# A change to a kernel

A Trainium2 kernel in raw Bass. Each change is traced through the code before it is run; then its result is given, and at the end why.

## The inputs

From the reference program:

~~~python
kernel_name = 'mk_adj_preln_d1_adj_r2_8ef8c2'
_drawn_inputs = setup_inputs
def setup_inputs(seed: int=0):
    np.random.seed(seed)
    _w = jnp.asarray
    def _rec_inputs():
        import jax
        import jax.numpy as jnp
        _gk = jax.random.key(seed)
        x = 7.22e-05 + 1 * jax.random.normal(jax.random.fold_in(_gk, 1), (32, 256, 128), jnp.float32)
        _a = jax.random.bernoulli(jax.random.fold_in(_gk, 2), 0.0078125, (32, 256, 256))
        _af = _a.astype(jnp.float32)
        adj = _af
        _nm = jnp.ones((32, 256), dtype=bool)
        nodemask = jnp.where(_nm, 1.0, 0.0).astype(jnp.float32)
        return (x, adj, nodemask)
    x, adj, nodemask = _rec_inputs()
    def _L0_gnn_setup():
        import jax, jax.numpy as jnp
        import numpy as np
        B, N, D, C, L = (64, 256, 128, 128, 5)
        EDGE_P = 0.02
        def _gru_cell(m, h, w_ih, w_hh, b_ih, b_hh):
            gi = m @ w_ih.T + b_ih
            gh = h @ w_hh.T + b_hh
            i_r, i_z, i_n = jnp.split(gi, 3, axis=-1)
            h_r, h_z, h_n = jnp.split(gh, 3, axis=-1)
            r = jax.nn.sigmoid(i_r + h_r)
            z = jax.nn.sigmoid(i_z + h_z)
            n = jnp.tanh(i_n + r * h_n)
            return (1.0 - z) * n + z * h
        key = jax.random.key(seed)
        ks = jax.random.split(key, 8)
        x = jax.random.normal(ks[0], (B, N, D), dtype=jnp.float32)
        adj = (jax.random.uniform(ks[1], (B, N, N)) < EDGE_P).astype(jnp.float32)
        mask = jnp.ones((B, N), dtype=jnp.float32)
        s = 1.0 / np.sqrt(C).astype(np.float32)
        weight = jax.random.uniform(ks[2], (L, C, C), minval=-s, maxval=s, dtype=jnp.float32)
        w_ih = jax.random.uniform(ks[3], (3 * C, C), minval=-s, maxval=s, dtype=jnp.float32)
        w_hh = jax.random.uniform(ks[4], (3 * C, C), minval=-s, maxval=s, dtype=jnp.float32)
        b_ih = jax.random.uniform(ks[5], (3 * C,), minval=-s, maxval=s, dtype=jnp.float32)
        b_hh = jax.random.uniform(ks[6], (3 * C,), minval=-s, maxval=s, dtype=jnp.float32)
        return dict(x=x, adj=adj, mask=mask, weight=weight, w_ih=w_ih, w_hh=w_hh, b_ih=b_ih, b_hh=b_hh)
    _L0_gnn_all = _L0_gnn_setup()
    _L0_gnn_in = {k: v for k, v in _L0_gnn_all.items() if k in ('weight', 'w_ih', 'w_hh', 'b_ih', 'b_hh')}
    del _L0_gnn_all
    return {'x': x, 'adj': adj, 'nodemask': nodemask, 'L0_gnn_weight': _L0_gnn_in['weight'], 'L0_gnn_w_ih': _L0_gnn_in['w_ih'], 'L0_gnn_w_hh': _L0_gnn_in['w_hh'], 'L0_gnn_b_ih': _L0_gnn_in['b_ih'], 'L0_gnn_b_hh': _L0_gnn_in['b_hh']}
def setup_inputs(seed=0):
    import zlib
    import numpy as np
    out = dict(_drawn_inputs(seed))
    spreads = {}
    factors = {}
    for name, (base, spread) in spreads.items():
        noise = np.random.default_rng([zlib.crc32(name.encode()), seed]).standard_normal(out[name].shape)
        drawn = base * np.exp(spread * noise) if base else spread * noise
        out[name] = jnp.asarray(drawn.astype(out[name].dtype))
    for name, factor in factors.items():
        out[name] = (out[name] * factor).astype(out[name].dtype)
    return out
~~~

## The kernel

This version passes the check below. Lines that stand in the diff are not repeated here, as marked.

~~~python
from contextlib import ExitStack
import concourse.bass as bass
from concourse import mybir
FP32 = mybir.dt.float32
FP16 = mybir.dt.float16
I32 = mybir.dt.int32
ALU = mybir.AluOpType
ACT = mybir.ActivationFunctionType
AX = mybir.AxisListType
B, N, D, L = 32, 256, 128, 5
G3 = 3 * D
PAIRS = B // 2
COLS = 2 * N
# ... lines 14 to 19 stand in the diff
S_A = 1.0 / 16.0
S_AGG = S_H * S_A
S_V = 2.0 ** 14
def gnn_program(nc, x, adj, nodemask, weight, w_ih, w_hh, b_ih, b_hh, out):
    x_v = x.rearrange("(t b) (k q) d -> t q (b k) d", b=2, q=128)
    adj_v = adj.rearrange("(t b) (k q) j -> t q (b k) j", b=2, q=128)
    out_v = out.rearrange("(t b) (k q) d -> t q (b k) d", b=2, q=128)
    mask_v = nodemask.rearrange("b (k q) -> (b k) q", q=128)
    ctx = ExitStack()
    with ctx:
        def sb(name, shape, dt):
            return ctx.enter_context(nc.sbuf_tensor(name, shape, dt))
        def pb(name, shape, dt=FP32):
            return ctx.enter_context(nc.psum_tensor(name, shape, dt))
        def sem(name):
            return ctx.enter_context(nc.semaphore(name))
# ... lines 36 to 42 stand in the diff
        ident = sb("ident", [128, 128], FP32)
        ident16 = sb("ident16", [128, 128], FP16)
        ones_row = sb("ones_row", [1, 128], FP32)
        minus_half = sb("minus_half", [128, CH], FP32)
        eps = sb("eps", [128, CH], FP32)
        rows = sb("rows", [70, 128], FP32)
        mask_t = sb("mask_t", [128, 2 * B], FP32)
        bias = sb("bias", [128, 6], FP32)
# ... lines 51 to 57 stand in the diff
        stats = [sb(f"stats{i}", [128, CH, 6], FP32) for i in range(2)]
        moments = [sb(f"moments{i}", [128, CH, 2], FP32) for i in range(2)]
        var_eps = [sb(f"var_eps{i}", [128, CH], FP32) for i in range(2)]
        rstd = [sb(f"rstd{i}", [128, CH], FP32) for i in range(2)]
        xn = [sb(f"xn{i}", [128, CH, D], FP32) for i in range(2)]
        agg = [sb(f"agg{i}", [128, 2, COLS], FP16) for i in range(2)]
        ru = [sb(f"ru{i}", [128, COLS], FP32) for i in range(2)]
# ... lines 65 to 77 stand in the diff
        y = [adj_in[i][:, 2:4, :].rearrange("p a c -> p (a c)") for i in range(2)]
        p_r = pb("p_r", [128, COLS])
        p_z = pb("p_z", [128, COLS])
# ... lines 81 to 93 stand in the diff
        s_ident = sem("ident_ready")
        s_ones = sem("ones_ready")
# ... lines 96 to 101 stand in the diff
        s_moments = sem("moments_ready")
        s_var = sem("var_eps_ready")
        s_rstd = sem("rstd_ready")
        s_xn = sem("xn_ready")
# ... lines 106 to 113 stand in the diff
        s_agglo = sem("agg_lo_ready")
        s_pr = sem("p_r_done")
        s_pz = sem("p_z_done")
        s_pin = sem("p_in_done")
        s_r = sem("r_ready")
        s_z = sem("z_ready")
        s_t = sem("t_ready")
        s_u = sem("u_ready")
        s_n = sem("n_ready")
        s_v = sem("v_own")
        s_zh = sem("zh_ready")
# ... lines 125 to 137 stand in the diff
            eng.wait_ge(s, count)
        def slot(s):
            return s % PAIRS if isinstance(s, int) else s & (PAIRS - 1)
# ... lines 141 to 156 stand in the diff
                for k in range(2):
                    step(i * 2 + k, LAST + 4 + k)
            for s in range(STEPS - 2, STEPS + 3):
                step(s, s)
        def first(k):
            return 0 <= k < PAIRS
        def inner(k):
            return 0 <= k < LAST
        def end(k):
            return LAST <= k < STEPS
        def real(k):
# ... lines 168 to 245 stand in the diff
                    wait(pe, s_ym, o)
                    for c in range(CH):
                        t = nc.tensor.transpose(p_x[:, c * 128:(c + 1) * 128],
# ... lines 249 to 279 stand in the diff
                    hi, lo = hT[:, slot(s), 0, :], hT[:, slot(s), 1, :]
                    ahi, alo = agg[k % 2][:, 0, :], agg[k % 2][:, 1, :]
                    def products(bank, gate, table, data, start, stop):
                        c = gate * D
                        nc.tensor.matmul(bank[:, :], table[:, 0, c:c + D], data[0], start=start, stop=False)
# ... lines 285 to 290 stand in the diff
                    products(p_r, 0, WT, (hi, lo), True, False)
                    wait(pe, s_agglo, s + 1)
                    products(p_r, 0, V, (ahi, alo), False, True).then_inc(s_pr, 1)
                    wait(pe, s_z, s)
                    products(p_z, 1, WT, (hi, lo), True, False)
                    products(p_z, 1, V, (ahi, alo), False, True).then_inc(s_pz, 1)
                    wait(pe, s_u, s)
                    products(p_in, 2, V, (ahi, alo), True, True).then_inc(s_pin, 1)
# ... lines 299 to 320 stand in the diff
                    nc.scalar.activation(hT[:, slot(o), 0, :], h[:, slot(o), :], ACT.Copy).then_inc(s_hi, 1)
# ... lines 322 to 333 stand in the diff
                if real(k + 1):
                    a = s + 1
# ... lines 336 to 349 stand in the diff
                    wait(act, s_pz, s + 1)
                    wait(act, s_hnew, s - 1)
                    nc.scalar.activation(z[k % 2][:, :], p_z[:, :], ACT.Sigmoid, bias=bias_z[:, :],
                                         scale=scales[:, 2:3]).then_inc(s_z, 1)
            run(act, step)
        @block.vector
        def _(dve):
            own = [0]
            def chained(ins):
# ... lines 359 to 436 stand in the diff
                if real(k - 1):
                    o, w = s - 1, (k - 1) % 2
                    wait(dve, s_n, o + 1)
                    nc.vector.scalar_tensor_tensor(n[w][:, :], z[w][:, :], 1.0, n[w][:, :],
                                                   ALU.subtract, ALU.mult).then_inc(s_v, 1)
                    wait(dve, s_v, o + 1)
                    wait(dve, s_zh, o + 1)
                    if end(k - 1):
                        wait(dve, s_ty, o - LAST - 1)
                        target = h_end[w]
                    else:
# ... lines 448 to 461 stand in the diff
                    nc.vector.tensor_tensor(agg[w][:, 1, :], p_agg[:, :], agg[w][:, 0, :], ALU.subtract
                                            ).then_inc(s_agglo, 1)
                if real(k):
                    if k == 0:
                        dve.wait_ge(s_bias, 2)
# ... lines 467 to 473 stand in the diff
            nc.gpsimd.memset(minus_half[:, :], -0.5)
            nc.gpsimd.memset(eps[:, :], EPS).then_inc(s_pool_own, 1)
            nc.gpsimd.memset(ident[:, :], 0.0).then_inc(s_pool_own, 1)
            pool.wait_ge(s_pool_own, 2)
            nc.gpsimd.affine_select(out=ident[:, :], in_=ident[:, :], compare_op=ALU.not_equal, fill=1.0, base=0,
                                    pattern=[[-1, 128]], channel_multiplier=1).then_inc(s_ident, 1)
# ... lines 480 to 487 stand in the diff
                    wait(pool, s_var, q + 1)
                    nc.gpsimd.tensor_tensor(rstd[w][:, :], var_eps[w][:, :], minus_half[:, :], ALU.pow
                                            ).then_inc(s_rstd, 1)
                if inner(k - 2):
                    o = s - 2
# ... lines 493 to 500 stand in the diff
                if end(k - 2):
                    o = s - 2 - LAST
                    w = k % 2
                    wait(pool, s_ym, o + 1)
                    nc.gpsimd.tensor_tensor(y[w], y[w], xs[:, slot(o), :, :].rearrange("p c d -> p (c d)"), ALU.add
                                            ).then_inc(s_y, 1)
                if real(k):
                    wait(pool, s_z, s + 1)
                    wait(pool, s_hnew, s - 1)
                    nc.gpsimd.tensor_tensor(zh[k % 2][:, :], z[k % 2][:, :], h[:, slot(s), :], ALU.mult
                                            ).then_inc(s_zh, 1)
            run(pool, step)
_INS = ["x", "adj", "nodemask", "L0_gnn_weight", "L0_gnn_w_ih", "L0_gnn_w_hh", "L0_gnn_b_ih", "L0_gnn_b_hh"]
def kernel(**inputs):
    import numpy as _np
    import concourse.bacc as _bacc
    from concourse import mybir as _mybir
    from concourse.bass_utils import run_bass_kernel_spmd as _run
    nc = _bacc.Bacc("TRN2", target_bir_lowering=False, num_devices=1)
    arrays, args = {}, []
    for name in _INS:
        a = _np.ascontiguousarray(inputs[name])
        arrays[f"in_{name}"] = a
        args.append(nc.dram_tensor(f"in_{name}", a.shape, _mybir.dt.from_np(a.dtype), kind="ExternalInput").ap())
    args.append(nc.dram_tensor("out_0", (B, N, D), FP32, kind="ExternalOutput").ap())
    gnn_program(nc, *args)
    return _run(nc, [arrays], core_ids=[0]).results[0]["out_0"]
~~~

## The check

Each version is built for the chip and then run in the instruction-level simulator with its race detector on. The run must end, and the outputs must be finite and agree with the reference within bounds. A version can fail by a data race, a semaphore race, a deadlock, NaN or inf, wrong values, a read of memory that it has not written, or a refusal by the build. The simulator fills memory that was never written with NaN and refuses most reads of bytes that still belong to an earlier tile. The race detector takes semaphore waits and drains, with what follows from them, as order. Queue order serves between TensorE's matmuls and transposes, except in the row-tile case below; on another engine it does not order a compute instruction's write after an earlier compute instruction's read, whatever the distance. It also counts as data races, when nothing orders them, two engines on one PSUM bank and 32-partition quadrant, reads included; two matmuls from different row tiles of one tiling mode into one bank and quadrant; and two Pool instructions in which different Q7 cores both read or both write the same 16 partitions, the cores being counted from each operand's start partition. A wait on an engine's compute instruction covers its earlier compute instructions. Most reads of SBUF or PSUM bytes last written under another tensor's name are refused, padding included.

## Change 1, to the kernel above

~~~diff
--- before.py
+++ after.py
@@ -14,6 +14,10 @@
 LOG_PAIRS = PAIRS.bit_length() - 1
 CH = COLS // 128
 STEPS = L * PAIRS
+PREP = 5
+RAW_PAIR = PREP + 3
+LOOP_END = (PAIRS - PREP) // 2 * 2
+X_GROUPS = [0, 2, PREP, PREP + 4, PAIRS]
 LAST = STEPS - PAIRS
 EPS = 1e-5
 S_H = 256.0
@@ -36,7 +40,7 @@
         xs = sb("xs", [128, PAIRS, CH, D], FP32)
         h = sb("h", [128, PAIRS, COLS], FP32)
         hT = sb("hT", [128, PAIRS, 2, COLS], FP16)
-        hN = sb("hN", [128, PAIRS, CH, 2, D], FP16)
+        hN = sb("hN", [128, PAIRS, 2, CH, D], FP16)
         A = sb("A", [128, PAIRS, CH, N], FP16)
         VT = sb("VT", [128, L, 2, G3], FP16)
         WT = sb("WT", [128, 2, G3], FP16)
@@ -51,7 +55,7 @@
         bias_r = sb("bias_r", [128, 1], FP32)
         bias_z = sb("bias_z", [128, 1], FP32)
         bias_hn = sb("bias_hn", [128, 1], FP32)
-        w_max = sb("w_max", [128, 2], FP32)
+        w_max = sb("w_max", [128, L + 2], FP32)
         top = sb("top", [1, 4], FP32)
         scales = sb("scales", [128, 3], FP32)
         adj_in = [sb(f"adj_in{i}", [128, CH, N], FP32) for i in range(2)]
@@ -65,13 +69,13 @@
         z = [sb(f"z{i}", [128, COLS], FP32) for i in range(2)]
         n = [sb(f"n{i}", [128, COLS], FP32) for i in range(2)]
         zh = [sb(f"zh{i}", [128, COLS], FP32) for i in range(2)]
-        raw = h[:, 8:PAIRS, :].rearrange("p a c -> p (a c)")
+        raw = h[:, RAW_PAIR:PAIRS, :].rearrange("p a c -> p (a c)")
         w_raw = raw[:, 0:640].rearrange("p (l e) -> p l e", l=L)
         ih_raw = raw[:, 640:1024].rearrange("p (g e) -> p g e", g=3)
         hh_raw = raw[:, 1024:1408].rearrange("p (g e) -> p g e", g=3)
         ihT = raw[:, 1408:1792]
         wlT = raw[:, 1792:2432].rearrange("p (l d) -> p l d", l=L)
-        raw2 = hT[:, 8:PAIRS, :, :].rearrange("p a t c -> p (a t c)").bitcast(FP32)
+        raw2 = hT[:, RAW_PAIR:PAIRS, :, :].rearrange("p a t c -> p (a t c)").bitcast(FP32)
         vf = raw2[:, 0:L * G3].rearrange("p (l f) -> p l f", l=L)
         wf = raw2[:, L * G3:(L + 1) * G3]
         h_end = [adj_in[i][:, 0:2, :].rearrange("p a c -> p (a c)") for i in range(2)]
@@ -81,13 +85,13 @@
         p_in = pb("p_in", [128, COLS])
         p_hn = pb("p_hn", [128, COLS])
         p_agg = pb("p_agg", [128, COLS])
-        p_tr = pb("p_tr", [128, CH, 2, D], FP16)
-        p_tp = pb("p_tp", [128, CH, 2, D], FP16)
         p_x = pb("p_x", [128, COLS])
-        v_banks = [p_r, p_z, p_in, p_agg, p_tr[:, :, :, :].rearrange("p c t d -> p (c t d)").bitcast(FP32)]
+        p_s0 = pb("p_s0", [128, COLS])
+        p_s1 = pb("p_s1", [128, COLS])
+        v_banks = [p_r, p_s0, p_agg, p_z, p_in]
         s_small_in = sem("small_in")
         s_w_in = [sem(f"w_in{i}") for i in range(3)]
-        s_x_in = [sem(f"x_in{i}") for i in range(2)]
+        s_x_in = [sem(f"x_in{i}") for i in range(4)]
         s_adj_in = [sem(f"adj_in_sem{i}") for i in range(2)]
         s_out = [sem(f"out_sent{i}") for i in range(2)]
         s_pool_own = sem("pool_own")
@@ -96,6 +100,7 @@
         s_dve_own = sem("dve_own")
         s_pe_setup = sem("pe_setup")
         s_setup_used = sem("setup_used")
+        s_whi = sem("weights_hi")
         s_weights = sem("weights_ready")
         s_bias = sem("bias_ready")
         s_stats_own = sem("stats_own")
@@ -106,8 +111,7 @@
         s_tx = sem("tx_done")
         s_h0hi = sem("h0_hi_ready")
         s_h0lo = sem("h0_lo_ready")
-        s_tp = sem("tp_done")
-        s_hn0 = sem("hn0_ready")
+        s_hn0 = [sem(f"hN0_ready{i}") for i in range(2)]
         s_a = sem("a_ready")
         s_agg = sem("agg_done")
         s_agghi = sem("agg_hi_ready")
@@ -125,13 +129,12 @@
         s_hnew = sem("h_new_ready")
         s_hi = sem("hi_ready")
         s_lo = sem("lo_ready")
-        s_tr = sem("tr_done")
-        s_hn = sem("hN_ready")
+        s_hn = [sem(f"hN_ready{i}") for i in range(2)]
         s_ty = sem("ty_done")
         s_ym = sem("y_masked")
         s_y = sem("y_ready")
         block = ctx.enter_context(nc.Block())
-        OWN_MAX, OWN_TOP, OWN_SCALES = 4, 9, 10
+        OWN_MAX, OWN_TOP = 4, 9
         def wait(eng, s, count):
             if isinstance(count, int) and count <= 0:
                 return
@@ -141,16 +144,16 @@
         def half(s):
             return s >> 1
         def run(eng, step):
-            for s in range(-4, 4):
+            for s in range(-PREP, 4):
                 step(s, s)
-            with eng.Fori(2, 6) as i:
+            with eng.Fori(2, LOOP_END // 2) as i:
                 for k in range(2):
                     step(i * 2 + k, 4 + k)
-            for s in range(12, 16):
+            for s in range(LOOP_END, PAIRS):
                 step(s, s)
-            with eng.Fori(8, LAST // 2) as i:
+            with eng.Fori(PAIRS // 2, LAST // 2) as i:
                 for k in range(2):
-                    step(i * 2 + k, 16 + k)
+                    step(i * 2 + k, PAIRS + k)
             for s in range(LAST, LAST + 4):
                 step(s, s)
             with eng.Fori(LAST // 2 + 2, STEPS // 2 - 1) as i:
@@ -168,78 +171,88 @@
             return 0 <= k < STEPS
         @block.sync
         def _(sp):
+            def load_x(g):
+                pairs = slice(X_GROUPS[g], X_GROUPS[g + 1])
+                sp.dma_start(xs[:, pairs, :, :].rearrange("q t c d -> q (t c) d"),
+                             x_v[pairs].rearrange("t q c d -> q (t c) d")
+                             ).then_inc(s_x_in[g], 16)
             sp.dma_start(ih_raw, w_ih.rearrange("(g f) e -> f g e", g=3)).then_inc(s_w_in[0], 16)
             sp.dma_start(w_raw, weight.rearrange("l d e -> d l e")).then_inc(s_w_in[2], 16)
-            sp.dma_start(hh_raw, w_hh.rearrange("(g f) e -> f g e", g=3)).then_inc(s_w_in[1], 16)
-            def load(q, k):
-                pair = nc.s_assert_within(q, 0, PAIRS - 1, skip_runtime_bounds_check_because="the loop ends there")
-                wait(sp, s_moments, q - 1)
-                sp.dma_start(xs[:, pair, :, :], x_v[pair]).then_inc(s_x_in[k % 2], 16)
-                wait(sp, s_a, q - 1)
-                sp.dma_start(adj_in[k % 2][:, :, :], adj_v[pair]).then_inc(s_adj_in[k % 2], 16)
-            for q in range(2):
-                load(q, q)
-            with sp.Fori(1, PAIRS // 2) as i:
-                for k in range(2):
-                    load(i * 2 + k, k)
-            def store(o, k):
-                pair = nc.s_assert_within(o, 0, PAIRS - 1, skip_runtime_bounds_check_because="the loop ends there")
-                wait(sp, s_y, o + 1)
-                sp.dma_start(out_v[pair], y[k % 2].rearrange("p (c d) -> p c d", c=CH)).then_inc(s_out[k % 2], 16)
-            with sp.Fori(0, PAIRS // 2) as i:
-                for k in range(2):
-                    store(i * 2 + k, k)
-            for k in range(2):
-                sp.wait_ge(s_out[k], 16 * (PAIRS // 2))
+            load_x(0)
+            def slot_of(s):
+                if isinstance(s, int):
+                    return slot(s)
+                return nc.s_assert_within(s - (s >> LOG_PAIRS) * PAIRS, 0, PAIRS - 1,
+                                          skip_runtime_bounds_check_because="it is s modulo PAIRS")
+            def pair_of(q):
+                return nc.s_assert_within(q, 0, PAIRS - 1, skip_runtime_bounds_check_because="the loops end there")
+            def step(s, k):
+                if k == -PREP + 1:
+                    load_x(1)
+                if k in (-2, 0):
+                    load_x(2 + (k == 0))
+                if first(k + PREP - 2):
+                    q, w = s + PREP - 2, (k + PREP - 2) % 2
+                    wait(sp, s_h0lo, q + 1)
+                    wait(sp, s_hn0[w], 16 * half(q))
+                    sp.dma_start_transpose(hN[:, pair_of(q), :, :, :].rearrange("p t c d -> p (t c) d"),
+                                           hT[:, pair_of(q), :, :].rearrange("p t c -> p (t c)")
+                                           ).then_inc(s_hn0[w], 16)
+                if inner(k - 2):
+                    o = s - 2
+                    wait(sp, s_lo, o + 1)
+                    wait(sp, s_hn[k % 2], 16 * half(o))
+                    sp.dma_start_transpose(hN[:, slot_of(o), :, :, :].rearrange("p t c d -> p (t c) d"),
+                                           hT[:, slot_of(o), :, :].rearrange("p t c -> p (t c)")
+                                           ).then_inc(s_hn[k % 2], 16)
+                if first(k + PREP + 1):
+                    q, w = s + PREP + 1, (k + PREP + 1) % 2
+                    wait(sp, s_a, q - 1)
+                    sp.dma_start(adj_in[w][:, :, :], adj_v[pair_of(q)]).then_inc(s_adj_in[w], 16)
+                if end(k - 2):
+                    o = s - 2 - LAST
+                    wait(sp, s_y, o + 1)
+                    sp.dma_start(out_v[pair_of(o)], y[k % 2].rearrange("p (c d) -> p c d", c=CH)
+                                 ).then_inc(s_out[k % 2], 16)
+            sp.dma_start(adj_in[0][:, :, :], adj_v[0]).then_inc(s_adj_in[0], 16)
+            run(sp, step)
+            for w in range(2):
+                sp.wait_ge(s_out[w], 16 * (PAIRS // 2))
         @block.tensor
         def _(pe):
-            pe.wait_ge(s_ident, 2)
-            pe.wait_ge(s_w_in[0], 16)
-            for g in range(3):
-                t = nc.tensor.transpose(p_r[:, g * D:(g + 1) * D], ih_raw[:, g, :], ident[:, :])
-            t.then_inc(s_pe_setup, 1)
-            pe.wait_ge(s_w_in[2], 16)
-            for l in range(L):
-                bank = p_z if l < 4 else p_in
-                c = (l % 4) * D
-                t = nc.tensor.transpose(bank[:, c:c + D], w_raw[:, l, :], ident[:, :])
-            t.then_inc(s_pe_setup, 1)
-            pe.wait_ge(s_w_in[1], 16)
-            for g in range(3):
-                t = nc.tensor.transpose(p_hn[:, g * D:(g + 1) * D], hh_raw[:, g, :], ident[:, :])
-            t.then_inc(s_pe_setup, 1)
-            pe.wait_ge(s_small_in, 48)
-            nc.tensor.transpose(p_x[:, 0:70], rows[:, :], ident[0:70, 0:70]).then_inc(s_pe_setup, 1)
-            pe.wait_ge(s_setup_used, 2)
-            for l in range(L):
-                nc.tensor.matmul(v_banks[l][:, 0:G3], wlT[:, l, :], ihT[:, :], start=True, stop=True
-                                 ).then_inc(s_pe_setup, 1)
-            pe.wait_ge(s_dve_own, OWN_MAX)
-            nc.tensor.transpose(p_hn[0:1, 384:512], w_max[:, 0:1], ident[:, :]).then_inc(s_pe_setup, 1)
-            pe.wait_ge(s_ones, 1)
-            pe.wait_ge(s_dve_own, OWN_TOP)
-            nc.tensor.matmul(p_hn[:, 384:387], ones_row[0:1, :], top[0:1, 0:3], start=True, stop=True
-                             ).then_inc(s_pe_setup, 1)
+            def setup(k):
+                if k == -PREP:
+                    pe.wait_ge(s_ident, 1)
+                    pe.wait_ge(s_w_in[0], 16)
+                    for g in range(3):
+                        t = nc.tensor.transpose(p_s0[:, g * D:(g + 1) * D], ih_raw[:, g, :], ident[:, :])
+                    t.then_inc(s_pe_setup, 1)
+                    pe.wait_ge(s_w_in[2], 16)
+                    for l in range(L):
+                        bank = p_z if l < 4 else p_in
+                        c = (l % 4) * D
+                        t = nc.tensor.transpose(bank[:, c:c + D], w_raw[:, l, :], ident[:, :])
+                    t.then_inc(s_pe_setup, 1)
+                    pe.wait_ge(s_w_in[1], 16)
+                    for g in range(3):
+                        t = nc.tensor.transpose(p_s1[:, g * D:(g + 1) * D], hh_raw[:, g, :], ident[:, :])
+                    t.then_inc(s_pe_setup, 1)
+                    pe.wait_ge(s_small_in, 48)
+                    nc.tensor.transpose(p_hn[:, 0:70], rows[:, :], ident[0:70, 0:70]).then_inc(s_pe_setup, 1)
+                    pe.wait_ge(s_setup_used, 2)
+                    for l in range(L):
+                        nc.tensor.matmul(v_banks[l][:, 0:G3], wlT[:, l, :], ihT[:, :], start=True, stop=True
+                                         ).then_inc(s_pe_setup, 1)
+                if k == -PREP + 2:
+                    pe.wait_ge(s_dve_own, OWN_MAX)
+                    nc.tensor.transpose(p_s1[0:1, 384:512], w_max[:, L + 1:L + 2], ident[:, :]
+                                        ).then_inc(s_pe_setup, 1)
+                    pe.wait_ge(s_ones, 1)
+                    pe.wait_ge(s_dve_own, OWN_TOP)
+                    nc.tensor.matmul(p_s1[:, 384:387], ones_row[0:1, :], top[0:1, 0:3], start=True, stop=True
+                                     ).then_inc(s_pe_setup, 1)
             def step(s, k):
-                if first(k + 3):
-                    q = s + 3
-                    wait(pe, s_xn, q + 1)
-                    wait(pe, s_h0hi, q)
-                    if k + 3 == 0:
-                        pe.wait_ge(s_bias, 1)
-                    for c in range(CH):
-                        t = nc.tensor.transpose(p_x[:, c * 128:(c + 1) * 128], xn[(k + 3) % 2][:, c, :], ident[:, :])
-                    t.then_inc(s_tx, 1)
-                if inner(k - 3):
-                    o = s - 3
-                    wait(pe, s_hi, o + 1)
-                    wait(pe, s_lo, o + 1)
-                    wait(pe, s_hn, o)
-                    for c in range(CH):
-                        for part in range(2):
-                            t = nc.tensor.transpose(p_tr[:, c, part, :], hT[:, slot(o), part, c * 128:(c + 1) * 128],
-                                                    ident16[:, :])
-                    t.then_inc(s_tr, 1)
+                setup(k)
                 if end(k - 2):
                     o = s - 2 - LAST
                     wait(pe, s_hnew, o + LAST + 1)
@@ -249,31 +262,29 @@
                                                 h_end[k % 2][:, c * 128:(c + 1) * 128], ident[:, :])
                     t.then_inc(s_ty, 1)
                 if real(k + 1):
-                    a = s + 1
+                    a, w = s + 1, (k + 1) % 2
                     if first(k + 1):
-                        wait(pe, s_hn0, a + 1)
+                        wait(pe, s_hn0[w], 16 * (half(a) + 1))
                         wait(pe, s_a, a + 1)
                         if k + 1 == 0:
-                            pe.wait_ge(s_weights, 1)
+                            pe.wait_ge(s_setup_used, 7)
                     else:
-                        wait(pe, s_hn, a + 1 - PAIRS)
+                        wait(pe, s_hn[w], 16 * (half(a - PAIRS) + 1))
                     wait(pe, s_agglo, a)
                     for b in range(2):
                         for m in range(4):
-                            half, part = m // 2, m % 2
-                            t = nc.tensor.matmul(p_agg[:, b * N:(b + 1) * N], hN[:, slot(a), 2 * b + half, part, :],
-                                                 A[:, slot(a), 2 * b + half, :], start=(m == 0), stop=(m == 3))
+                            hf, part = m // 2, m % 2
+                            t = nc.tensor.matmul(p_agg[:, b * N:(b + 1) * N], hN[:, slot(a), part, 2 * b + hf, :],
+                                                 A[:, slot(a), 2 * b + hf, :], start=(m == 0), stop=(m == 3))
                     t.then_inc(s_agg, 1)
-                if first(k + 2):
-                    q = s + 2
-                    wait(pe, s_h0hi, q + 1)
-                    wait(pe, s_h0lo, q + 1)
-                    wait(pe, s_hn0, q)
+                if first(k + PREP - 1):
+                    q = s + PREP - 1
+                    wait(pe, s_xn, q + 1)
+                    wait(pe, s_h0hi, q)
                     for c in range(CH):
-                        for part in range(2):
-                            t = nc.tensor.transpose(p_tp[:, c, part, :], hT[:, slot(q), part, c * 128:(c + 1) * 128],
-                                                    ident16[:, :])
-                    t.then_inc(s_tp, 1)
+                        t = nc.tensor.transpose(p_x[:, c * 128:(c + 1) * 128], xn[(k + PREP - 1) % 2][:, c, :],
+                                                ident[:, :])
+                    t.then_inc(s_tx, 1)
                 if real(k):
                     middle = PAIRS <= k < LAST
                     layer = (s >> LOG_PAIRS) if middle else k // PAIRS
@@ -285,6 +296,10 @@
                         nc.tensor.matmul(bank[:, :], table[:, 0, c:c + D], data[1], start=False, stop=False)
                         return nc.tensor.matmul(bank[:, :], table[:, 1, c:c + D], data[0], start=False, stop=stop)
                     V = VT[:, layer, :, :]
+                    if k == 0:
+                        pe.wait_ge(s_weights, 1)
+                    if k == PAIRS:
+                        pe.wait_ge(s_weights, 2)
                     wait(pe, s_t, s)
                     products(p_hn, 2, WT, (hi, lo), True, True)
                     wait(pe, s_r, s)
@@ -299,22 +314,33 @@
             run(pe, step)
         @block.scalar
         def _(act):
-            act.dma_start(rows[0:64, :], mask_v).then_inc(s_small_in, 16)
-            act.dma_start(rows[64:67, :], b_ih.rearrange("(g f) -> g f", g=3)).then_inc(s_small_in, 16)
-            act.dma_start(rows[67:70, :], b_hh.rearrange("(g f) -> g f", g=3)).then_inc(s_small_in, 16)
-            act.wait_ge(s_pe_setup, 1)
-            nc.scalar.activation(ihT[:, :], p_r[:, 0:G3], ACT.Copy).then_inc(s_setup_used, 1)
-            act.wait_ge(s_pe_setup, 2)
-            nc.scalar.activation(wlT[:, 0:4, :].rearrange("p l d -> p (l d)"), p_z[:, :], ACT.Copy)
-            nc.scalar.activation(wlT[:, 4, :], p_in[:, 0:D], ACT.Copy).then_inc(s_setup_used, 1)
-            for l in range(L):
-                act.wait_ge(s_pe_setup, 5 + l)
-                nc.scalar.activation(vf[:, l, :], v_banks[l][:, 0:G3], ACT.Copy).then_inc(s_setup_used, 1)
-            act.wait_ge(s_dve_own, OWN_SCALES)
-            act.wait_ge(s_setup_used, 7)
-            nc.scalar.activation(VT[:, :, 0, :], vf[:, :, :], ACT.Copy, scale=scales[:, 0:1])
-            nc.scalar.activation(WT[:, 0, :], wf[:, :], ACT.Copy, scale=scales[:, 1:2]).then_inc(s_setup_used, 1)
+            def setup(k):
+                if k == -PREP:
+                    act.dma_start(hh_raw, w_hh.rearrange("(g f) e -> f g e", g=3)).then_inc(s_w_in[1], 16)
+                    act.dma_start(rows[0:64, :], mask_v).then_inc(s_small_in, 16)
+                    act.dma_start(rows[64:67, :], b_ih.rearrange("(g f) -> g f", g=3)).then_inc(s_small_in, 16)
+                    act.dma_start(rows[67:70, :], b_hh.rearrange("(g f) -> g f", g=3)).then_inc(s_small_in, 16)
+                    act.wait_ge(s_pe_setup, 1)
+                    nc.scalar.activation(ihT[:, :], p_s0[:, 0:G3], ACT.Copy).then_inc(s_setup_used, 1)
+                    act.wait_ge(s_pe_setup, 2)
+                    nc.scalar.activation(wlT[:, 0:4, :].rearrange("p l d -> p (l d)"), p_z[:, :], ACT.Copy)
+                    nc.scalar.activation(wlT[:, 4, :], p_in[:, 0:D], ACT.Copy).then_inc(s_setup_used, 1)
+                    for l in range(L):
+                        act.wait_ge(s_pe_setup, 5 + l)
+                        nc.scalar.activation(vf[:, l, :], v_banks[l][:, 0:G3], ACT.Copy).then_inc(s_setup_used, 1)
+                if k == -PREP + 3:
+                    act.wait_ge(s_bias, 2)
+                    nc.scalar.activation(WT[:, 0, :], wf[:, :], ACT.Copy, scale=scales[:, 1:2])
+                    act.wait_ge(s_setup_used, 7)
+                    nc.scalar.activation(VT[:, 0, 0, :], vf[:, 0, :], ACT.Copy, scale=scales[:, 0:1]
+                                         ).then_inc(s_whi, 1)
+                if k == 0:
+                    nc.scalar.activation(VT[:, 1:L, 0, :], vf[:, 1:L, :], ACT.Copy, scale=scales[:, 0:1]
+                                         ).then_inc(s_whi, 1)
+                if k + PREP - 1 == RAW_PAIR:
+                    act.wait_ge(s_weights, 2)
             def step(s, k):
+                setup(k)
                 if inner(k - 2):
                     o = s - 2
                     wait(act, s_hnew, o + 1)
@@ -322,12 +348,10 @@
                 if real(k - 1):
                     o = s - 1
                     wait(act, s_u, o + 1)
-                    if k == 1:
-                        act.wait_ge(s_bias, 2)
                     nc.scalar.activation(n[(k - 1) % 2][:, :], ru[(k - 1) % 2][:, :], ACT.Tanh,
                                          bias=bias[:, 2:3], scale=scales[:, 2:3]).then_inc(s_n, 1)
-                if first(k + 3):
-                    q = s + 3
+                if first(k + PREP - 1):
+                    q = s + PREP - 1
                     wait(act, s_tx, q + 1)
                     nc.scalar.activation(h[:, slot(q), :], p_x[:, :], ACT.Relu, scale=S_H)
                     nc.scalar.activation(hT[:, slot(q), 0, :], p_x[:, :], ACT.Relu, scale=S_H).then_inc(s_h0hi, 1)
@@ -336,14 +360,8 @@
                     wait(act, s_agg, a + 1)
                     wait(act, s_pin, a - 1)
                     nc.scalar.activation(agg[(k + 1) % 2][:, 0, :], p_agg[:, :], ACT.Copy).then_inc(s_agghi, 1)
-                if first(k + 2):
-                    q = s + 2
-                    wait(act, s_tp, q + 1)
-                    nc.scalar.activation(hN[:, slot(q), :, :, :], p_tp[:, :, :, :], ACT.Copy).then_inc(s_hn0, 1)
                 if real(k):
                     wait(act, s_pr, s + 1)
-                    if k == 0:
-                        act.wait_ge(s_bias, 2)
                     wait(act, s_n, s - 1)
                     nc.scalar.activation(ru[k % 2][:, :], p_r[:, :], ACT.Sigmoid, bias=bias_r[:, :],
                                          scale=scales[:, 2:3]).then_inc(s_r, 1)
@@ -359,78 +377,91 @@
                 own[0] += 1
                 ins.then_inc(s_dve_own, 1)
                 dve.wait_ge(s_dve_own, own[0])
-            def setup():
-                nc.vector.memset(ones_row[:, :], 1.0).then_inc(s_ones, 1)
-                dve.wait_ge(s_pe_setup, 3)
-                nc.vector.tensor_copy(wf[:, :], p_hn[:, 0:G3]).then_inc(s_dve_own, 1)
-                own[0] += 1
-                dve.wait_ge(s_pe_setup, 4)
-                nc.vector.tensor_scalar(mask_t[:, :], p_x[:, 0:64], 1.0 / S_H, None, ALU.mult)
-                chained(nc.vector.tensor_copy(bias[:, :], p_x[:, 64:70]))
-                nc.vector.tensor_tensor(bias_r[:, :], bias[:, 0:1], bias[:, 3:4], ALU.add)
-                nc.vector.tensor_tensor(bias_z[:, :], bias[:, 1:2], bias[:, 4:5], ALU.add).then_inc(s_bias, 1)
-                dve.wait_ge(s_setup_used, 7)
-                nc.vector.tensor_reduce(w_max[:, 0:1], vf[:, :, :], AX.XY, ALU.max, apply_absolute_value=True)
-                chained(nc.vector.tensor_reduce(w_max[:, 1:2], wf[:, :], AX.X, ALU.max, apply_absolute_value=True))
-                chained(nc.vector.tensor_tensor(w_max[:, 0:1], w_max[:, 0:1], w_max[:, 1:2], ALU.max))
-                assert own[0] == OWN_MAX
-                dve.wait_ge(s_pe_setup, 10)
-                chained(nc.vector.tensor_reduce(top[:, 3:4], p_hn[0:1, 384:512], AX.X, ALU.max))
-                chained(nc.vector.tensor_scalar(top[:, 3:4].bitcast(I32), top[:, 3:4].bitcast(I32), 0x7F800000, None,
-                                                ALU.bitwise_and))
-                chained(nc.vector.tensor_scalar(top[:, 3:4], top[:, 3:4], 2.0 ** -60, 2.0 ** 100, ALU.max, ALU.min))
-                chained(nc.vector.reciprocal(top[:, 0:1], top[:, 3:4]))
-                nc.vector.tensor_scalar(top[:, 2:3], top[:, 3:4], 1.0 / (S_V * S_AGG), None, ALU.mult)
-                nc.vector.tensor_scalar(top[:, 1:2], top[:, 0:1], S_V * S_AGG / S_H, None, ALU.mult)
-                chained(nc.vector.tensor_scalar(top[:, 0:1], top[:, 0:1], S_V, None, ALU.mult))
-                assert own[0] == OWN_TOP
-                dve.wait_ge(s_pe_setup, 11)
-                chained(nc.vector.tensor_copy(scales[:, :], p_hn[:, 384:387]))
-                assert own[0] == OWN_SCALES
-                nc.vector.tensor_scalar(bias_hn[:, :], bias[:, 5:6], scales[:, 0:1], S_AGG, ALU.mult, ALU.mult
-                                        ).then_inc(s_bias, 1)
-                dve.wait_ge(s_setup_used, 8)
-                nc.vector.scalar_tensor_tensor(VT[:, :, 1, :], vf[:, :, :], scales[:, 0:1], VT[:, :, 0, :],
-                                               ALU.mult, ALU.subtract)
-                nc.vector.scalar_tensor_tensor(WT[:, 1, :], wf[:, :], scales[:, 1:2], WT[:, 0, :],
-                                               ALU.mult, ALU.subtract).then_inc(s_weights, 1)
+            def setup(k):
+                if k == -PREP:
+                    nc.vector.memset(ones_row[:, :], 1.0).then_inc(s_ones, 1)
+                if k == -PREP + 1:
+                    dve.wait_ge(s_pe_setup, 3)
+                    nc.vector.tensor_copy(wf[:, :], p_s1[:, 0:G3]).then_inc(s_dve_own, 1)
+                    own[0] += 1
+                    dve.wait_ge(s_pe_setup, 4)
+                    nc.vector.tensor_scalar(mask_t[:, :], p_hn[:, 0:64], 1.0 / S_H, None, ALU.mult)
+                    chained(nc.vector.tensor_copy(bias[:, :], p_hn[:, 64:70]))
+                    nc.vector.tensor_tensor(bias_r[:, :], bias[:, 0:1], bias[:, 3:4], ALU.add)
+                    nc.vector.tensor_tensor(bias_z[:, :], bias[:, 1:2], bias[:, 4:5], ALU.add).then_inc(s_bias, 1)
+                    nc.vector.tensor_reduce(w_max[:, L:L + 1], wf[:, :], AX.X, ALU.max, apply_absolute_value=True)
+                if k == -PREP + 2:
+                    for l in range(L):
+                        dve.wait_ge(s_setup_used, 3 + l)
+                        t = nc.vector.tensor_reduce(w_max[:, l:l + 1], vf[:, l, :], AX.X, ALU.max,
+                                                    apply_absolute_value=True)
+                    chained(t)
+                    chained(nc.vector.tensor_reduce(w_max[:, L + 1:L + 2], w_max[:, 0:L + 1], AX.X, ALU.max))
+                    assert own[0] == OWN_MAX
+                    dve.wait_ge(s_pe_setup, 10)
+                    chained(nc.vector.tensor_reduce(top[:, 3:4], p_s1[0:1, 384:512], AX.X, ALU.max))
+                    chained(nc.vector.tensor_scalar(top[:, 3:4].bitcast(I32), top[:, 3:4].bitcast(I32), 0x7F800000,
+                                                    None, ALU.bitwise_and))
+                    chained(nc.vector.tensor_scalar(top[:, 3:4], top[:, 3:4], 2.0 ** -60, 2.0 ** 100,
+                                                    ALU.max, ALU.min))
+                    chained(nc.vector.reciprocal(top[:, 0:1], top[:, 3:4]))
+                    nc.vector.tensor_scalar(top[:, 2:3], top[:, 3:4], 1.0 / (S_V * S_AGG), None, ALU.mult)
+                    nc.vector.tensor_scalar(top[:, 1:2], top[:, 0:1], S_V * S_AGG / S_H, None, ALU.mult)
+                    chained(nc.vector.tensor_scalar(top[:, 0:1], top[:, 0:1], S_V, None, ALU.mult))
+                    assert own[0] == OWN_TOP
+                    dve.wait_ge(s_pe_setup, 11)
+                    chained(nc.vector.tensor_copy(scales[:, :], p_s1[:, 384:387]))
+                    nc.vector.tensor_scalar(bias_hn[:, :], bias[:, 5:6], scales[:, 0:1], S_AGG, ALU.mult, ALU.mult
+                                            ).then_inc(s_bias, 1)
+                if k == -PREP + 3:
+                    dve.wait_ge(s_whi, 1)
+                    nc.vector.scalar_tensor_tensor(WT[:, 1, :], wf[:, :], scales[:, 1:2], WT[:, 0, :],
+                                                   ALU.mult, ALU.subtract)
+                    nc.vector.scalar_tensor_tensor(VT[:, 0, 1, :], vf[:, 0, :], scales[:, 0:1], VT[:, 0, 0, :],
+                                                   ALU.mult, ALU.subtract).then_inc(s_weights, 1)
+                if k == 1:
+                    dve.wait_ge(s_whi, 2)
+                    nc.vector.scalar_tensor_tensor(VT[:, 1:L, 1, :], vf[:, 1:L, :], scales[:, 0:1], VT[:, 1:L, 0, :],
+                                                   ALU.mult, ALU.subtract).then_inc(s_weights, 1)
             def step(s, k):
+                setup(k)
                 if real(k - 1):
                     o, w = s - 1, (k - 1) % 2
                     wait(dve, s_pin, o + 1)
                     wait(dve, s_t, o + 1)
                     nc.vector.tensor_tensor(ru[w][:, :], ru[w][:, :], p_in[:, :], ALU.add).then_inc(s_u, 1)
-                if first(k + 4):
-                    q, w = s + 4, (k + 4) % 2
-                    dve.wait_ge(s_x_in[w], 16 * (half(q) + 1))
+                if first(k + PREP):
+                    q, w = s + PREP, (k + PREP) % 2
+                    group = max(g for g in range(4) if X_GROUPS[g] <= k + PREP)
+                    dve.wait_ge(s_x_in[group], 16)
                     for c in range(CH):
                         t = nc.vector.bn_stats(stats[w][:, c, :], xs[:, slot(q), c, :])
                     t.then_inc(s_stats_own, 1)
-                if inner(k - 3):
-                    o = s - 3
-                    wait(dve, s_tr, o + 1)
-                    nc.vector.tensor_copy(hN[:, slot(o), :, :, :], p_tr[:, :, :, :]).then_inc(s_hn, 1)
                 if end(k - 2):
-                    o = s - 2 - LAST
-                    w = k % 2
+                    o, w = s - 2 - LAST, k % 2
                     wait(dve, s_ty, o + 1)
                     wait(dve, s_out[w], 16 * half(o))
-                    j = slot(o) * CH
                     nc.vector.tensor_tensor(y[w].rearrange("p (c d) -> p c d", c=CH),
                                             p_x[:, :].rearrange("p (c d) -> p c d", c=CH),
-                                            mask_t[:, bass.ds(j, CH)].unsqueeze(2).to_broadcast([128, CH, D]),
-                                            ALU.mult).then_inc(s_ym, 1)
-                if first(k + 3):
-                    q, w = s + 3, (k + 3) % 2
-                    dve.wait_ge(s_adj_in[w], 16 * (half(q) + 1))
-                    if first(k + 4):
+                                            mask_t[:, bass.ds(slot(o) * CH, CH)].unsqueeze(2)
+                                            .to_broadcast([128, CH, D]), ALU.mult).then_inc(s_ym, 1)
+                if first(k + PREP - 1):
+                    q, w = s + PREP - 1, (k + PREP - 1) % 2
+                    wait(dve, s_rstd, q + 1)
+                    wait(dve, s_tx, q - 1)
+                    for c in range(CH):
+                        t = nc.vector.tensor_scalar(xn[w][:, c, :], xs[:, slot(q), c, :], moments[w][:, c, 0:1],
+                                                    rstd[w][:, c:c + 1], ALU.subtract, ALU.mult)
+                    t.then_inc(s_xn, 1)
+                    wait(dve, s_adj_in[w], 16 * (half(q) + 1))
+                    if first(k + PREP):
                         wait(dve, s_stats_own, q + 2)
                     nc.vector.tensor_scalar(A[:, slot(q), :, :], adj_in[w][:, :, :], 0.0, S_A,
                                             ALU.not_equal, ALU.mult).then_inc(s_a, 1)
-                if first(k + 4):
-                    q, w = s + 4, (k + 4) % 2
-                    if k + 4 == 0:
-                        wait(dve, s_stats_own, 1)
+                if first(k + PREP):
+                    w = (k + PREP) % 2
+                    if k + PREP == 0:
+                        dve.wait_ge(s_stats_own, 1)
                     for c in range(CH):
                         t = nc.vector.bn_aggr(moments[w][:, c, :], stats[w][:, c, :])
                     t.then_inc(s_moments, 1)
@@ -448,14 +479,6 @@
                         target = h[:, slot(o), :]
                     nc.vector.scalar_tensor_tensor(target, n[w][:, :], -S_H, zh[w][:, :],
                                                    ALU.mult, ALU.add).then_inc(s_hnew, 1)
-                if first(k + 4):
-                    q, w = s + 4, (k + 4) % 2
-                    wait(dve, s_rstd, q + 1)
-                    wait(dve, s_tx, q - 1)
-                    for c in range(CH):
-                        t = nc.vector.tensor_scalar(xn[w][:, c, :], xs[:, slot(q), c, :], moments[w][:, c, 0:1],
-                                                    rstd[w][:, c:c + 1], ALU.subtract, ALU.mult)
-                    t.then_inc(s_xn, 1)
                 if real(k + 1):
                     a, w = s + 1, (k + 1) % 2
                     wait(dve, s_agghi, a + 1)
@@ -467,7 +490,6 @@
                     wait(dve, s_r, s + 1)
                     nc.vector.scalar_tensor_tensor(ru[k % 2][:, :], p_hn[:, :], bias_hn[:, :], ru[k % 2][:, :],
                                                    ALU.add, ALU.mult).then_inc(s_t, 1)
-            setup()
             run(dve, step)
         @block.gpsimd
         def _(pool):
@@ -480,8 +502,8 @@
             pool.wait_ge(s_ident, 1)
             nc.gpsimd.tensor_copy(ident16[:, :], ident[:, :]).then_inc(s_ident, 1)
             def step(s, k):
-                if first(k + 4):
-                    q, w = s + 4, (k + 4) % 2
+                if first(k + PREP):
+                    q, w = s + PREP, (k + PREP) % 2
                     wait(pool, s_moments, q + 1)
                     nc.gpsimd.tensor_tensor(var_eps[w][:, :], moments[w][:, :, 1], eps[:, :], ALU.add
                                             ).then_inc(s_var, 1)
@@ -493,8 +515,8 @@
                     wait(pool, s_hi, o + 1)
                     nc.gpsimd.tensor_tensor(hT[:, slot(o), 1, :], h[:, slot(o), :], hT[:, slot(o), 0, :],
                                             ALU.subtract).then_inc(s_lo, 1)
-                if first(k + 3):
-                    q = s + 3
+                if first(k + PREP - 1):
+                    q = s + PREP - 1
                     wait(pool, s_h0hi, q + 1)
                     nc.gpsimd.tensor_tensor(hT[:, slot(q), 1, :], h[:, slot(q), :], hT[:, slot(q), 0, :],
                                             ALU.subtract).then_inc(s_h0lo, 1)
~~~

### Trace

1. Hunks in order.
- Constants: PREP=5, RAW_PAIR=8, LOOP_END=(16-5)//2*2=10, X_GROUPS=[0,2,5,9,16].
- hN becomes [128,16,2,CH,D]; w_max grows to 7 columns; raw and raw2 still start at pair 8.
- PSUM: p_tr and p_tp go, p_s0 and p_s1 come; v_banks = p_r, p_s0, p_agg, p_z, p_in.
- Semaphores: four s_x_in, new s_whi, s_hn0 and s_hn become pairs, s_tp and s_tr go.
- run(): new bounds. SP: grouped x loads, DMA transposes hT->hN, adj loads and stores inside step.
- PE: setup in steps, hN transposes removed, tx moved. ACT: setup spread, hN0 copy removed.
- DVE: setup spread, xn moved before bn_aggr, hN copy removed. Pool: offsets 5 and 4.

2. Trips of run. Steps -5..3; `Fori(2, 5)` gives s=4..9 with k=4,5; then 10..15; `Fori(8, 32)` gives 16..63; the tail is as before. For `first(k + PREP)`, s=9 gives q=14, k=10 gives 15, k=11 stops. SP adj: pair 0 is preloaded, k=-5 gives q=1, s=9 gives q=15, k=10 stops. SP hN0: k=-3 gives 0, s=9 gives 12, k=12 gives 15. Every pair occurs once, and parities of s and k agree.

3. x groups. q=0,1 use group 0, 2..4 group 1, 5..8 group 2, 9..15 group 3. Inside the loop k+5 is 9 or 10, both group 3, and q=9..14 really belongs there. Group 1 is issued at SP -4 and needed at DVE -3; group 2 at -2, needed at 0; group 3 at 0, needed at 4. In x_v the pair stride 65536 is 4 times the c stride 16384, so (t c) merges. Each has its own semaphore.

4. PSUM. The eight banks are p_r, p_z, p_in, p_hn, p_agg, p_x, p_s0, p_s1: exactly full. Can the V product for l=1 hit p_s0 while ACT reads it for ihT? PE has `pe.wait_ge(s_setup_used, 2)`, and ihT is increment 1. The same wait frees p_z and p_in. p_s1 takes the w_max row after OWN_MAX, which follows the wf copy. p_agg, after its V product, is next used at k=-1 after `s_setup_used, 7`. p_hn, read by DVE at k=-4, is next written at k=0 after s_weights 1. p_r, p_z and p_in lie behind the same wait. Closed.

5. Setup counts. s_dve_own: wf 1, bias 2, `chained(t)` 3, max of the row 4 = OWN_MAX; top ops 5, 6, 7, 8, then 9 = OWN_TOP; scales 10. w_max column L is written before `chained(t)`, so the wait covers it. s_pe_setup: 1..4, 5..9, 10, 11. PE now waits for s_ident 1, the affine_select; it no longer reads ident16. The write of top[:,0:1] after a read of it by the preceding instruction has no wait between them. Those two instructions are unchanged in text and order from the checked version, and nothing was removed between them, so no new exposure arises.

6. Weights. ACT waits s_bias 2 (after scales and wf), writes WT hi and VT layer 0 hi, increments s_whi to 1; DVE writes the lows, s_weights=1; PE waits at k=0. Layers 1..4: ACT at 0, DVE at 1, PE waits 2 at k==16, where layer 1 starts. Closed.

7. Raw regions. Pair 8 of h and hT holds raw weights and vf. ACT writes pair 8 at k=4, and `if k + PREP - 1 == RAW_PAIR` is true at k=4, before both writes. s_weights 2 follows the last vf read by DVE and, through s_whi 2, by ACT; the PE reads of ihT and wlT precede through s_setup_used. Pool's low half follows s_h0hi 9. All are views of the same h and hT tensors, so names agree.

8. DVE statistics. bn_aggr for pair s+5 overwrites moments last read by xn(s+3), same engine. Does a wait stand between? Step s waits s_rstd s+5; Pool made it after s_moments s+5, whose bn_aggr was issued after xn(s+3) in step s-1. Ordered. stats: bn_stats(s+5) overwrites what bn_aggr(s+3) read; the s_rstd wait for s+3 in step s-1 covers it. bn_aggr(s+5) reads stats after `s_stats_own, q + 2` = s+6; at k=-5 the wait of 1 serves. xn waits s_tx q-1. On Pool, var_eps(q) follows moments(q), which follows rstd(q-1), so the pow reading the old value is over. rstd(q) follows bn_aggr(q), issued after xn(q-1), hence after xn(q-2).

9. Transposes. Each call reads hT as [128,1024] fp16 and writes hN as [128,8,128]; block t*4+c matches the PE index `hN[:, slot(a), part, 2 * b + hf, :]`. Two bytes, 128 partitions, SBUF destination, issued on SP: the constraints in the Trainium skill's "DMA: Bandwidth & Descriptors" hold, and one issuing stream avoids its two-stream corruption. The body of dma_start_transpose, with its three-dimensional output and register offset, is not printed.

10. Transpose semaphores. q=0 waits nothing, q=2 waits s_hn0[0] 16, q=4 waits 32: one in flight per semaphore, so PE's 16*(half(a)+1) cannot be filled by a later DMA, the hazard that page warns of. s_hn is the same: o=14 waits 112, then reaches 128; PE for a=30 waits 16*(7+1)=128. s_adj_in: load q follows s_a q-1, after DVE consumed q-2. s_out is guarded by the DVE wait before y.

11. Lost waits. PE no longer waits s_hi or s_lo before products at s>=16. It waited s_hn for s-16 at aggregation in step s-1; that DMA was issued after s_lo, itself after s_hi. First layer: s_hn0 follows s_h0lo. hN slot overwrite: s_lo(o) follows h_new(o), which follows aggregation and products of o. hT overwrite: ACT at o follows h_new(o), which follows PE's wait for the earlier transpose DMA of that slot. DVE's overwrite of h follows s_zh(o), issued on Pool after the old lo. Closed.

12. Deadlock. DVE step s needs rstd(s+4) from Pool step s-1, adj(s+4) from SP step s-2. SP step s-2 needs h0lo(s+1) from Pool s-3, lo(s-4) from Pool s-2, and s_a s+3 from DVE s-2. Pool s-1 needs moments(s+4) from DVE s-1. ACT step s waits tx(s+4), which PE issues after agg(s+1) and after xn(s+4) of DVE step s; DVE reaches xn before waiting for s_n or s_agghi. All edges go backward or follow order within the step. In setup, PE at -3 waits DVE at -3, whose inputs come from ACT and PE at -5. No cycle. The tail: SP store o=15 at k=81 exists, and its total is 16*8 per parity.

13. Space. Five 32768-byte arrays make 163840; VT 7680, WT 1536, adj_in 8192, agg 4096, xn 4096, ru/z/n/zh 16384 bring 205824; ident 512, ident16 256, ones 512, rows 512, mask 256 make 207872, plus some hundreds for the small tiles. The limit is about 208 KiB, and growth is 20 bytes. Fits.

14. Names: `hf` no longer shadows `half`, which PE now calls, and the bn_aggr block uses only w. Nothing in the printed lines fails. The riskiest new access is the SBUF-to-SBUF transpose into hN at a register slot, ordered by `wait(sp, s_lo, o + 1)` before and `wait(pe, s_hn[w], ...)` after. What remains is whether the builder takes its form. The forecast is a pass.

Verdict before the run: it passes the check (chance of passing: 80 in 100).

### Result

The version passed the check.

## Why change 1 passed

A near version failed with a semaphore race:

~~~text
SemaphoreRace: SP (I-70) increments semaphore 129:hN0_ready0 from 16 to 32 and is not ordered after PE (I-326)'s wait for it >= 16, which can be met by SP (I-61) (incremented it to 16) and also by this update: on hardware the wait may pass after either.
~~~

From that version to this one:

~~~diff
--- before.py
+++ after.py
@@ -180,4 +180,9 @@
             sp.dma_start(w_raw, weight.rearrange("l d e -> d l e")).then_inc(s_w_in[2], 16)
             load_x(0)
+            def slot_of(s):
+                if isinstance(s, int):
+                    return slot(s)
+                return nc.s_assert_within(s - (s >> LOG_PAIRS) * PAIRS, 0, PAIRS - 1,
+                                          skip_runtime_bounds_check_because="it is s modulo PAIRS")
             def pair_of(q):
                 return nc.s_assert_within(q, 0, PAIRS - 1, skip_runtime_bounds_check_because="the loops end there")
@@ -190,12 +195,14 @@
                     q, w = s + PREP - 2, (k + PREP - 2) % 2
                     wait(sp, s_h0lo, q + 1)
-                    sp.dma_start_transpose(hN[:, slot(q), :, :, :].rearrange("p t c d -> p (t c) d"),
-                                           hT[:, slot(q), :, :].rearrange("p t c -> p (t c)")
+                    wait(sp, s_hn0[w], 16 * half(q))
+                    sp.dma_start_transpose(hN[:, pair_of(q), :, :, :].rearrange("p t c d -> p (t c) d"),
+                                           hT[:, pair_of(q), :, :].rearrange("p t c -> p (t c)")
                                            ).then_inc(s_hn0[w], 16)
                 if inner(k - 2):
                     o = s - 2
                     wait(sp, s_lo, o + 1)
-                    sp.dma_start_transpose(hN[:, slot(o), :, :, :].rearrange("p t c d -> p (t c) d"),
-                                           hT[:, slot(o), :, :].rearrange("p t c -> p (t c)")
+                    wait(sp, s_hn[k % 2], 16 * half(o))
+                    sp.dma_start_transpose(hN[:, slot_of(o), :, :, :].rearrange("p t c d -> p (t c) d"),
+                                           hT[:, slot_of(o), :, :].rearrange("p t c -> p (t c)")
                                            ).then_inc(s_hn[k % 2], 16)
                 if first(k + PREP + 1):
@@ -263,5 +270,5 @@
                             pe.wait_ge(s_setup_used, 7)
                     else:
-                        wait(pe, s_hn[w], 16 * (half(a) + 1 - PAIRS // 2))
+                        wait(pe, s_hn[w], 16 * (half(a - PAIRS) + 1))
                     wait(pe, s_agglo, a)
                     for b in range(2):
~~~

The most breakable place is one semaphore per parity shared by successive transpose DMAs. In the near version SP waited only on `wait(sp, s_h0lo, q + 1)` before each first-layer transpose. Nothing kept the parity-0 transpose of pair 2 from starting while that of pair 0 was in flight. PE, waiting for `16 * (half(a) + 1)` = 16 at a=0, could then be satisfied by increments from both. The message states this: SP (I-70) raises hN0_ready0 from 16 to 32, unordered after PE (I-326)'s wait for 16, which SP (I-61) also meets. Likely I-61 is q=0 and I-70 is q=2.

`wait(sp, s_hn0[w], 16 * half(q))` closes it: q=2 is issued only at 16, q=4 at 32, so each threshold belongs to one transfer. `wait(sp, s_hn[k % 2], 16 * half(o))` does the same for later layers; that those waits are needed is not run, as the message names only hN0.

The deciding rule comes from the message, and the Trainium skill's "DMA: Bandwidth & Descriptors" agrees: up to 16 engines add to the count separately, so two DMAs in flight on one semaphore can fill it early, before the first has landed.

Transposed data reaches PE only through these counts, including for later layers, where the former PE waits on `s_hi` and `s_lo` are gone. The simulator pass does not prove the chip's timing.

The trace in hindsight. The forecast was right. Step 10 decided it: waits 0, 16, 32 on s_hn0[0] keep one transpose in flight per semaphore, the exact gap the near version's message reports.

A false statement, in step 12: DVE at -3, "whose inputs come from ACT and PE at -5". It also waits for `s_pe_setup` 10 and 11, which PE increments at -3, since PE at -5 stops at 9. The exchange alternates OWN_MAX=4, 10, OWN_TOP=9, 11, so no cycle follows.

Step 5 closed the overwrite of `top[:, 0:1]` on its being unchanged, not on an ordering line; the result settles only that the check accepts it. Steps 9 and 14 left open whether the builder takes the transpose's form; the pass settles that.

To carry over. When a copy made by an in-order engine becomes a series of DMAs on one semaphore whose counts a consumer waits for one by one, check that each DMA's issuer first waits for the full count of the previous DMA on that semaphore, or that something else orders the next increment after that full count or after the consumer's wait.
